# A change to a kernel

A Trainium2 kernel in raw Bass. Each change is traced through the code before it is run; then its result is given, and at the end why.

## The inputs

The reference program's inputs, by name, type and shape:

~~~text
x: float32 [64, 32, 512]
itok_Bx16_0_63: int32 [64, 16]
itok_B_207_1644: int32 [64]
itok_B_0_7: int32 [64]
itok_B_0_23: int32 [64]
itok_B_4_50: int32 [64]
L0_cond_Wq: float32 [4096, 512]
L0_cond_Wk: float32 [1024, 512]
L0_cond_Wv: float32 [1024, 512]
L0_cond_Wo: float32 [512, 4096]
L0_cond_q_norm_w: float32 [128]
L0_cond_k_norm_w: float32 [128]
L0_cond_k_cache: float32 [64, 32, 8, 128]
L0_cond_v_cache: float32 [64, 32, 8, 128]
L1_cond_W: float32 [512, 512]
L1_cond_Wr: float32 [8, 512]
L1_cond_A: float32 [8, 16, 512]
L1_cond_B: float32 [8, 512, 16]
L2_cond_W: float32 [512, 512]
L2_cond_b: float32 [512]
L2_cond_lora_As: float32 [32, 512, 16]
L2_cond_lora_Bs: float32 [32, 16, 512]
L3_cond_A: float32 [64, 512, 16]
L3_cond_B: float32 [64, 16, 512]
~~~

## The kernel

This version passes the check below. Parts that the changes do not touch are left out, as marked.

~~~python
from contextlib import ExitStack
import concourse.bass as bass
from concourse import mybir
from concourse.alu_op_type import AluOpType as ALU
ACT = mybir.ActivationFunctionType
AX = mybir.AxisListType
F32 = mybir.dt.float32
F32R = mybir.dt.float32r
I32 = mybir.dt.int32
U32 = mybir.dt.uint32
P = 128
B, S, D = 64, 32, 512
DC = D // P
TOK = B * S
TB = P // S
NT = TOK // P
HQ, HK, HD = 32, 8, 128
REP = HQ // HK
NPP, PSIZE, PAGES = 16, 32, 64
L = NPP * PSIZE
KEYS = L + S
KC = L // P
ROWS = REP * S
SLICE = 512
NQ, NK, NV = HQ * HD // SLICE, HK * HD // SLICE, HK * HD // SLICE
NSL = NQ + NK + NV
HS = SLICE // HD
HALF = HD // 2
SCALE = float(HD) ** -0.5
RMS_EPS = 1e-6
NEG = -1e30
OWN_KEY = -3.0e9
E, R1 = 8, 16
LANG_BIAS = 5.0
MOE_SCALING = 2.0
R2, LORA_SCALING = 16, 2.0
R3 = 16
TWO_PI_HI, TWO_PI_MID, TWO_PI_LO = 6.28125, 0.0019350051879882812, 3.0199157663446332e-07
ROUND = 12582912.0
PI_IN = 3.1415925
def at_least(engine, sem, value):
    if not (isinstance(value, int) and value <= 0):
        engine.wait_ge(sem, value)
def decoder(nc, x_t, x_rows, w_qkv, wo_t, q_norm_w, k_norm_w, inv_freq, k_pages, v_rows, block_table, seqlens,
            lang, slot2, slot3, w1_t, wr_a_t, b1_rows, w2_t, bias2, a2_rows, b2_rows, b3_rows, a3_rows, out):
    with ExitStack() as whole:
        def sem(name):
            return whole.enter_context(nc.semaphore(name))
        ident = whole.enter_context(nc.sbuf_tensor("ident", [P, P], F32))
        q_dram = nc.dram_tensor("q_spill", (B, HD, HQ * S), F32, kind="Internal").ap()
        k_dram = nc.dram_tensor("k_spill", (B, HD, HK * S), F32, kind="Internal").ap()
        v_dram = nc.dram_tensor("v_spill", (TOK, HK * HD), F32, kind="Internal").ap()
        o_dram = nc.dram_tensor("o_spill", (B, HD, HQ * S), F32, kind="Internal").ap()
        with ExitStack() as ctx:
            def sb(name, shape, dt=F32):
                return ctx.enter_context(nc.sbuf_tensor(name, shape, dt))
            seq_f = sb("seq_f", [P, B])
            pages = sb("pages", [P, B * NPP], I32)
            page_row = sb("page_row", [P, B * KC], I32)
            in_page_i = sb("in_page_i", [P, 1], I32)
            key_index = sb("key_index", [P, KEYS])
# ... lines 62 to 67 left out
def project(nc, sem, ident, seq_f, pages, page_row, in_page_i, key_index, x_t, w_qkv, q_norm_w, k_norm_w, inv_freq,
            block_table, seqlens, q_dram, k_dram, v_dram):
    MM_BANKS = 4
    QUARTER = 4
    PAIRS = NSL // 2
    PS = 2 * NT
    with ExitStack() as ctx:
        def sb(name, shape, dt=F32):
            return ctx.enter_context(nc.sbuf_tensor(name, shape, dt))
# ... lines 77 to 101 left out
        TRIG = NT * HALF
        def trig_view(ap):
            return ap.rearrange("p (t f) -> p t f", f=HALF)
# ... lines 105 to 110 left out
        acc = [ctx.enter_context(nc.psum_tensor(f"acc{i}", [P, SLICE], F32)) for i in range(MM_BANKS)]
        flip = [ctx.enter_context(nc.psum_tensor(f"flip{i}", [P, SLICE], F32)) for i in range(2)]
# ... lines 113 to 128 left out
        summed = sem("summed")
# ... lines 130 to 139 left out
        KIND = ["q"] * (NQ // 2) + ["k"] * (NK // 2) + ["v"] * (NV // 2)
        QKS = (NQ + NK) * NT
        def over_pairs(engine, emit):
            emit(0, "q", None)
            with engine.Fori(1, NQ // 2) as p:
                emit(p, "q", "q")
            for p in range(NQ // 2, PAIRS):
                emit(p, KIND[p], KIND[p - 1])
        with nc.Block() as block:
            @block.sync
            def _(sp):
                sp.dma_start(w_raw[:, 0], w_qkv[0]).then_inc(w_in[0], 16)
                sp.dma_start(x_raw[:, 0], x_t[0]).then_inc(x_in[0], 16)
                sp.dma_start(seq_i[:, :], seqlens.partition_broadcast(P)).then_inc(consts_in, 16)
                sp.dma_start(freq[:, :], inv_freq.partition_broadcast(P)).then_inc(consts_in, 16)
                sp.dma_start(norm_q[:, :], q_norm_w.partition_broadcast(P)).then_inc(consts_in, 16)
                sp.dma_start(norm_k[:, :], k_norm_w.partition_broadcast(P)).then_inc(consts_in, 16)
                sp.dma_start(pages[:, :], block_table.partition_broadcast(P)).then_inc(consts_in, 16)
                sp.dma_start(x_raw[:, 1], x_t[1]).then_inc(x_in[1], 16)
                sp.dma_start(w_raw[:, 1], w_qkv[1]).then_inc(w_in[1], 16)
                for q in range(2, NT // QUARTER):
                    sp.wait_ge(x_split, q - 1)
                    sp.dma_start(x_raw[:, q % 2], x_t[q]).then_inc(x_in[q % 2], 16)
                def emit(p, kind, before):
                    for par in range(2):
                        s = p * 2 + par
                        if kind != "v":
                            sp.wait_ge(w_split, DC * s + DC)
                            sp.dma_start(w_raw[:, par], w_qkv[bass.ds(s + 2, 1)].rearrange("a p c n -> (a p) c n")
                                         if not isinstance(s, int) else w_qkv[s + 2]).then_inc(w_in[par], 16)
                        for g in range(NT // QUARTER):
                            buf = stage[:, g % 2]
                            if kind == "v":
                                sp.wait_ge(staged_v, NT * s - QKS + QUARTER * (g + 1))
                                n = s - NQ - NK
                                dst = v_dram[g * QUARTER * P:(g + 1) * QUARTER * P, n * SLICE:(n + 1) * SLICE]
                                sp.dma_start(dst.rearrange("(t p) n -> p t n", p=P),
                                             buf.rearrange("p (t n) -> p t n", n=SLICE)).then_inc(stored[g % 2], 16)
                            else:
                                sp.wait_ge(staged_qk, NT * s + QUARTER * (g + 1))
                                to, n = (q_dram, s) if kind == "q" else (k_dram, s - NQ)
                                b0 = g * QUARTER * TB
                                dst = to[b0:b0 + QUARTER * TB, :, bass.ds(n * HS * S, HS * S)]
                                sp.dma_start(dst.rearrange("b d n -> d b n"),
                                             buf.rearrange("p (b n) -> p b n", n=HS * S)).then_inc(stored[g % 2], 16)
                over_pairs(sp, emit)
                for i in range(2):
                    sp.wait_ge(stored[i], 16 * NSL * (NT // QUARTER) // 2)
            @block.gpsimd
            def _(pool):
                nc.gpsimd.memset(ident[:, :], 0.0).then_inc(ident_done, 1)
                pool.wait_ge(ident_done, 1)
                nc.gpsimd.affine_select(out=ident[:, :], in_=ident[:, :], compare_op=ALU.not_equal, fill=1.0,
                                        base=0, pattern=[[-1, P]], channel_multiplier=1).then_inc(ident_done, 1)
                pool.wait_ge(ident_done, 2)
                for i in range(TB):
                    nc.gpsimd.iota(in_page_i[PSIZE * i:PSIZE * (i + 1), :], [[0, 1]], base=0, channel_multiplier=1)\
                        .then_inc(iota_done, 1)
                pool.wait_ge(iota_done, TB)
                nc.gpsimd.iota(key_i[:, :], [[1, L]], base=0, channel_multiplier=0).then_inc(iota_done, 1)
                def split(s, par, c):
                    nc.gpsimd.tensor_copy(w_hi[:, par, c], w_raw[:, par, c]).then_inc(w_hi_done, 1)
                    pool.wait_ge(w_hi_done, DC * s + c + 1)
                    nc.gpsimd.tensor_sub(w_lo[:, par, c], w_raw[:, par, c], w_hi[:, par, c].bitcast(F32))\
                        .then_inc(w_split, 1)
                pool.wait_ge(w_in[0], 16)
                for c in range(DC):
                    split(0, 0, c)
                pool.wait_ge(trig_done, 3)
                pool.wait_ge(consts_in, 16 * 5)
                def table(to, trig, w):
                    nc.gpsimd.tensor_mul(to, trig[:, :, :], w.unsqueeze(1).broadcast_to([P, NT, HALF]))\
                        .then_inc(tables_k, 1)
                table(straight["k"][:, :, 0:HALF], cos, norm_k[:, 0:HALF])
                table(straight["k"][:, :, HALF:HD], cos, norm_k[:, HALF:HD])
                table(crossed["k"][:, :, 0:HALF], nsin, norm_k[:, HALF:HD])
                table(crossed["k"][:, :, HALF:HD], sin, norm_k[:, 0:HALF])
                pool.wait_ge(tables_k, 4)
                pool.wait_ge(tables_q, 4)
                def emit(p, kind, before):
                    for j in range(PS):
                        n = p * PS + j
                        par, t = j // NT, j % NT
                        s = p * 2 + par + 1
                        splits = t in (3, 6, 9, 12) and not (kind == "v" and par == 1)
                        if splits and t == 3:
                            pool.wait_ge(w_in[1 - par], 16 * p + 16 if par == 0 else 16 * p + 32)
                            at_least(pool, mm_done, NT * (s - 1))
                        lag = kind if j >= 2 else before
                        if lag in ("q", "k"):
                            m, i = n - 2, j % 2
                            pool.wait_ge(drained, m + 1)
                            at_least(pool, roped_done, m - 1)
                            cr = crossed[lag]
                            for lo, hi in ((0, HALF), (HALF, 0)):
                                last = nc.gpsimd.tensor_mul(
                                    part_c[:, i, :, lo:lo + HALF], normed[:, i, :, hi:hi + HALF],
                                    cr[:, (j - 2) % NT, lo:lo + HALF].unsqueeze(1).broadcast_to([P, HS, HALF]))
                            last.then_inc(crossed_done, 1)
                        if splits:
                            split(s, 1 - par, t // 3 - 1)
                over_pairs(pool, emit)
            @block.scalar
            def _(act):
                for q in range(NT // QUARTER):
                    act.wait_ge(x_in[q % 2], 16 * (q // 2 + 1))
                    cols = slice(q * QUARTER * P, (q + 1) * QUARTER * P)
                    nc.scalar.activation(x_hi[:, :, cols], x_raw[:, q % 2], ACT.Copy).then_inc(x_hi_done, 1)
                    if q == 0:
                        act.wait_ge(angles_done, 1)
                        nc.scalar.activation(sin[:, :, :], reduced[:, :, :], ACT.Sin).then_inc(trig_done, 1)
                        nc.scalar.activation(nsin[:, :, :], reduced[:, :, :], ACT.Sin, scale=-1.0).then_inc(trig_done, 1)
                        act.wait_ge(angles_done, 2)
                        nc.scalar.activation(cos[:, :, :], angle[:, :, :], ACT.Sin).then_inc(trig_done, 1)
                def emit(p, kind, before):
                    for j in range(PS):
                        n = p * PS + j
                        lag, i = (kind if j >= 1 else before), (j - 1) % 2
                        if lag in ("q", "k"):
                            act.wait_ge(summed, n)
                            nc.scalar.activation(rms[:, i], sumsq[:, i], ACT.Sqrt, bias=eps[:, 0:1], scale=1.0 / HD)\
                                .then_inc(rooted, 1)
                        if kind != "v":
                            act.wait_ge(mm_done, n + 1)
                            nc.scalar.activation(squares[:, j % 2], acc[j % MM_BANKS][:, :].rearrange(
                                "p (h d) -> p h d", d=HD), ACT.Square).then_inc(squared, 1)
                        if lag in ("q", "k"):
                            act.wait_ge(rstd_done, n)
                            at_least(act, roped_done, n - 2)
                            for h in range(HS):
                                last = nc.scalar.activation(normed[:, i, h],
                                                            acc[(j - 1) % MM_BANKS][:, h * HD:(h + 1) * HD],
                                                            ACT.Copy, scale=rstd[:, i, h:h + 1])
                            last.then_inc(drained, 1)
                        if kind == "v":
                            act.wait_ge(mm_done, n + 1)
                            t = j % NT
                            if t % QUARTER == 0:
                                g = t // QUARTER
                                s = p * 2 + j // NT
                                act.wait_ge(stored[g % 2], 16 * (s * 2 + g // 2))
                            nc.scalar.activation(stage[:, (t // QUARTER) % 2, (t % QUARTER) * SLICE:(t % QUARTER + 1) * SLICE],
                                                 acc[j % MM_BANKS][:, :], ACT.Copy).then_inc(staged_v, 1)
                over_pairs(act, emit)
            @block.vector
            def _(dve):
                steps = [0]
                def link(ins):
                    steps[0] += 1
                    ins.then_inc(table_step, 1)
                    dve.wait_ge(table_step, steps[0])
# ... lines 291 to 300 left out
                link(nc.vector.tensor_tensor(angle[:, :, :], pos[:, :].unsqueeze(2).broadcast_to([P, NT, HALF]),
                                             freq[:, :].unsqueeze(1).broadcast_to([P, NT, HALF]), ALU.mult))
                def reduce(to, quarter, last):
                    link(nc.vector.tensor_scalar(turns[:, :, :], angle[:, :, :], 1.0 / 6.283185307179586, quarter,
                                                 ALU.mult, ALU.add))
# ... lines 306 to 322 left out
                def lower(q):
                    dve.wait_ge(x_hi_done, q + 1)
                    cols = slice(q * QUARTER * P, (q + 1) * QUARTER * P)
                    nc.vector.tensor_tensor(x_lo[:, :, cols], x_raw[:, q % 2], x_hi[:, :, cols].bitcast(F32),
                                            ALU.subtract).then_inc(x_split, 1)
                lower(0)
                dve.wait_ge(trig_done, 3)
# ... lines 330 to 337 left out
                dve.wait_ge(tables_q, 4)
                def emit(p, kind, before):
                    if kind == "k":
                        dve.wait_ge(tables_k, 4)
                    for j in range(PS):
                        n = p * PS + j
                        if (kind if j >= 1 else before) in ("q", "k"):
                            i = (j - 1) % 2
                            dve.wait_ge(rooted, n)
                            nc.vector.reciprocal(rstd[:, i], rms[:, i]).then_inc(rstd_done, 1)
                        if kind != "v":
                            dve.wait_ge(squared, n + 1)
                            nc.vector.tensor_reduce(sumsq[:, j % 2], squares[:, j % 2], AX.X, ALU.add).then_inc(summed, 1)
                        lag = kind if j >= 2 else before
                        if lag in ("q", "k"):
                            m, i, t = n - 2, j % 2, (j - 2) % NT
                            at_least(dve, roped_done, m)
                            dve.wait_ge(drained, m + 1)
                            nc.vector.tensor_tensor(part_s[:, :, :], normed[:, i],
                                                    straight[lag][:, t].unsqueeze(1).broadcast_to([P, HS, HD]),
                                                    ALU.mult).then_inc(straight_done, 1)
                            dve.wait_ge(straight_done, m + 1)
                            dve.wait_ge(crossed_done, m + 1)
                            at_least(dve, flipped, m - 1)
                            nc.vector.tensor_tensor(roped[:, i], part_s[:, :, :], part_c[:, i], ALU.add)\
                                .then_inc(roped_done, 1)
                        lag = kind if j >= 4 else before
                        if lag in ("q", "k"):
                            m, t = n - 4, (j - 4) % NT
                            dve.wait_ge(flipped, m + 1)
                            g, s2 = t // QUARTER, (p * 2 + (j - 4) // NT) * 2
                            if t % QUARTER == 0:
                                at_least(dve, stored[g % 2], 16 * (s2 + g // 2))
                            to = stage[:, g % 2, (t % QUARTER) * SLICE:(t % QUARTER + 1) * SLICE]
                            nc.vector.tensor_copy(to.rearrange("p (b h s) -> p b h s", h=HS, s=S),
                                                  flip[j % 2][:, :].rearrange("p (h b s) -> p b h s", h=HS, s=S))\
                                .then_inc(staged_qk, 1)
                over_pairs(dve, emit)
            @block.tensor
            def _(pe):
                pe.wait_ge(ident_done, 2)
                def emit(p, kind, before):
                    for j in range(PS):
                        n = p * PS + j
                        par, t = j // NT, j % NT
                        if t == 0:
                            pe.wait_ge(w_split, DC * (p * 2 + par) + DC)
                        if isinstance(p, int) and p == 0 and par == 0 and t % QUARTER == 0:
                            pe.wait_ge(x_split, t // QUARTER + 1)
                        if kind == "v":
                            if j < MM_BANKS:
                                pe.wait_ge(drained, n - MM_BANKS + 1)
                            else:
                                pe.wait_ge(staged_v, j - MM_BANKS + 1)
                        else:
                            at_least(pe, drained, n - MM_BANKS + 1)
                        bank = acc[j % MM_BANKS][:, :]
                        for c in range(DC):
                            toks = slice(t * P, (t + 1) * P)
                            pe.matmul(bank, x_hi[:, c, toks], w_hi[:, par, c], start=c == 0, stop=False)
                            pe.matmul(bank, x_hi[:, c, toks], w_lo[:, par, c], start=False, stop=False)
                            last = pe.matmul(bank, x_lo[:, c, toks], w_hi[:, par, c], start=False, stop=c == DC - 1)
                        last.then_inc(mm_done, 1)
                        lag = kind if j >= 3 else before
                        if lag in ("q", "k"):
                            m, i = n - 3, (j - 3) % 2
                            pe.wait_ge(roped_done, m + 1)
                            at_least(pe, staged_qk, m - 1)
                            for h in range(HS):
                                last = pe.transpose(flip[i][:, h * P:(h + 1) * P], roped[:, i, h], ident[:, :])
                            last.then_inc(flipped, 1)
                over_pairs(pe, emit)
def attend(nc, sem, ident, seq_f, pages, page_row, in_page_i, key_index, k_pages, v_rows, q_dram, k_dram, v_dram, o_dram):
    UNITS = 2 * HK
    PAIRS = B // 2
    SLOTS = NPP + 1
    CUT = 9 * PSIZE
    BANK = 512
    with ExitStack() as ctx:
        def sb(name, shape, dt=F32):
            return ctx.enter_context(nc.sbuf_tensor(name, shape, dt))
        def ps(name, shape):
            return ctx.enter_context(nc.psum_tensor(name, shape, F32))
        q_t = sb("q_t", [P, 2, HK, ROWS])
        k_t = sb("k_t", [P, 2, SLOTS, HK, PSIZE])
        v_c = sb("v_c", [P, 2, KC, HK * HD])
        v_own = sb("v_own", [S, 2, HK * HD])
        v_row = sb("v_row", [P, 2, KC], I32)
        past = sb("past", [P, KEYS])
        mask = sb("mask", [P, 2, KEYS])
        scores = sb("scores", [P, 2, KEYS])
        probs = sb("probs", [P, 2, KEYS])
        neg_max = sb("neg_max", [P, 2])
        row_sum = sb("row_sum", [P, 2])
        inv_sum = sb("inv_sum", [P, 2])
        p_t = sb("p_t", [P, 2, KC, ROWS])
        p_t_own = sb("p_t_own", [S, 2, ROWS])
        o_t = sb("o_t", [P, 2, HK, ROWS])
        s_banks = [ps(f"s_bank{i}", [P, 2 * BANK]) for i in range(2)]
        s_run = [x[:, BANK - CUT:BANK - CUT + KEYS] for x in s_banks]
        pt_a = ps("pt_a", [P, BANK])
        pt_b = ps("pt_b", [P, BANK])
        o_banks = [ps(f"o_bank{i}", [P, BANK]) for i in range(2)]
        qk_in = [sem("qk_in0"), sem("qk_in1")]
        v_in = [sem("v_in0"), sem("v_in1")]
        v_own_in = [sem("v_own_in0"), sem("v_own_in1")]
        v_named = sem("v_named")
        past_done = sem("past_done")
        scored = sem("scored")
        masked_in = sem("mask_built")
        masked = sem("masked")
        weighed = sem("weighed")
        inverted = sem("inverted")
        normed = sem("weights_normed")
        turned = sem("weights_turned")
        pt_a_out = sem("pt_a_out")
        pt_b_out = sem("pt_b_out")
        summed = sem("values_summed")
        o_out = sem("o_out")
        o_stored = [sem("o_stored0"), sem("o_stored1")]
        QK_DMAS = 2 + NPP
        def over_pairs(engine, emit, tail=None):
            emit(0, True)
            with engine.Fori(1, PAIRS) as p:
                emit(p, False)
            if tail:
                tail(PAIRS)
        with nc.Block() as block:
            @block.sync
            def _(sp):
                def store(p, par, b):
                    sp.wait_ge(o_out, b * HK + HK)
                    sp.dma_start(o_dram[bass.ds(b, 1)].rearrange("b d n -> (b d) n"),
                                 o_t[:, par].rearrange("p g n -> p (g n)")).then_inc(o_stored[par], 16)
                def emit(p, first):
                    for par in range(2):
                        b = p * 2 + par
                        at_least(sp, scored, (b - 1) * HK)
                        sp.dma_start(q_t[:, par].rearrange("p g n -> p (g n)"),
                                     q_dram[bass.ds(b, 1)].rearrange("b d n -> (b d) n")).then_inc(qk_in[par], 16)
                        sp.dma_start(k_t[:, par, NPP].rearrange("p g n -> p (g n)"),
                                     k_dram[bass.ds(b, 1)].rearrange("b d n -> (b d) n")).then_inc(qk_in[par], 16)
                        _, page = nc.values_load_multi_w_load_instructions(
                            pages[0:1, bass.ds(b * NPP, NPP)], engines=[mybir.EngineType.SP], min_val=0,
                            max_val=PAGES - 1, skip_runtime_bounds_check_because="the table names pages of the cache")
                        for i in range(NPP):
                            sp.dma_start(k_t[:, par, i].rearrange("p g n -> p (g n)"),
                                         k_pages[bass.ds(page[i], 1)].rearrange("b d n -> (b d) n"))\
                                .then_inc(qk_in[par], 16)
                        at_least(sp, summed, (b - 1) * HK)
                        sp.dma_start(v_own[:, par], v_dram[bass.ds(b * S, S), :]).then_inc(v_own_in[par], 16)
                        if not first:
                            store(p, par, b - 2)
                def tail(p):
                    for par in range(2):
                        store(p, par, p * 2 + par - 2)
                    for par in range(2):
                        sp.wait_ge(o_stored[par], 16 * PAIRS)
                over_pairs(sp, emit, tail)
            @block.gpsimd
            def _(pool):
                def emit(p, first):
                    for par in range(2):
                        b = p * 2 + par
                        at_least(pool, summed, (b - 1) * HK)
                        nc.gpsimd.tensor_add(v_row[:, par], page_row[:, bass.ds(b * KC, KC)],
                                             in_page_i[:, :].broadcast_to([P, KC])).then_inc(v_named, 1)
                        at_least(pool, masked_in, b)
                        pool.wait_ge(v_named, b + 1)
                        nc.gpsimd.tensor_sub(past[:, :], key_index[:, :],
                                             seq_f[:, bass.ds(b, 1)].broadcast_to([P, KEYS])).then_inc(past_done, 1)
                        for c in range(KC):
                            pool.indirect_dma_start(
                                out=v_c[:, par, c], out_offset=None, in_=v_rows[:, :],
                                in_offset=bass.IndirectOffsetOnAxis(ap=v_row[:, par, c:c + 1], axis=0))\
                                .then_inc(v_in[par], 16)
                over_pairs(pool, emit)
            @block.scalar
            def _(act):
                def pt_evacuate(n, i):
                    act.wait_ge(turned, n + 1)
                    at_least(act, summed, n - 1)
                    nc.scalar.activation(p_t[:, i, 2:4].rearrange("p c n -> p (c n)"), pt_b[:, 0:2 * ROWS], ACT.Copy)
                    nc.scalar.activation(p_t_own[:, i], pt_b[0:S, 2 * ROWS:3 * ROWS], ACT.Copy).then_inc(pt_b_out, 1)
                def o_evacuate(n, p, j):
                    par, g = (j // HK) % 2, j % HK
                    act.wait_ge(summed, n + 1)
                    if g == 0:
                        at_least(act, o_stored[par], p * 16)
                    nc.scalar.activation(o_t[:, par, g], o_banks[j % 2][:, 0:ROWS], ACT.Copy).then_inc(o_out, 1)
                def emit(p, first):
                    for j in range(UNITS):
                        n = p * UNITS + j
                        if not (first and j < 2):
                            pt_evacuate(n - 2, j % 2)
                        if not (first and j < 3):
                            o_evacuate(n - 3, p if j >= 3 else p - 1, (j - 3) % UNITS)
                        act.wait_ge(masked, n + 1)
                        at_least(act, turned, n - 1)
                        nc.scalar.activation(probs[:, j % 2], scores[:, j % 2], ACT.Exp, scale=-1.0,
                                             bias=neg_max[:, j % 2:j % 2 + 1],
                                             accum_out=row_sum[:, j % 2:j % 2 + 1]).then_inc(weighed, 1)
                def tail(p):
                    n = p * UNITS
                    for j in range(3):
                        if j < 2:
                            pt_evacuate(n + j - 2, j % 2)
                        o_evacuate(n + j - 3, p - 1, (j - 3) % UNITS)
                over_pairs(act, emit, tail)
            @block.vector
            def _(dve):
                def pt_evacuate(n, i):
                    dve.wait_ge(turned, n + 1)
                    at_least(dve, summed, n - 1)
                    nc.vector.tensor_copy(p_t[:, i, 0:2].rearrange("p c n -> p (c n)"), pt_a[:, 0:2 * ROWS])\
                        .then_inc(pt_a_out, 1)
                def invert(n, i):
                    dve.wait_ge(weighed, n + 1)
                    nc.vector.reciprocal(inv_sum[:, i:i + 1], row_sum[:, i:i + 1]).then_inc(inverted, 1)
                def normalise(n, i):
                    nc.vector.tensor_scalar(probs[:, i], probs[:, i], inv_sum[:, i:i + 1], None, ALU.mult)\
                        .then_inc(normed, 1)
                def emit(p, first):
                    for j in range(UNITS):
                        n = p * UNITS + j
                        par, g, i = j // HK, j % HK, j % 2
                        if not (first and j < 2):
                            pt_evacuate(n - 2, i)
                        if g == 0:
                            b = p * 2 + par
                            dve.wait_ge(past_done, b + 1)
                            nc.vector.tensor_scalar(mask[:, par], past[:, :], 0.0, NEG, ALU.is_ge, ALU.mult)\
                                .then_inc(masked_in, 1)
                            dve.wait_ge(masked_in, b + 1)
                        if not (first and j < 1):
                            invert(n - 1, 1 - i)
                            dve.wait_ge(inverted, n)
                            dve.wait_ge(scored, n + 1)
                            normalise(n - 1, 1 - i)
                        else:
                            dve.wait_ge(scored, n + 1)
                        nc.vector.tensor_tensor_reduce(out=scores[:, i], in0=s_run[i], in1=mask[:, par],
                                                       scale=-SCALE, scalar=3.0e38, op0=ALU.add, op1=ALU.min,
                                                       accum_out=neg_max[:, i:i + 1]).then_inc(masked, 1)
                def tail(p):
                    n = p * UNITS
                    pt_evacuate(n - 2, 0)
                    invert(n - 1, 1)
                    dve.wait_ge(inverted, n)
                    normalise(n - 1, 1)
                    pt_evacuate(n - 1, 1)
                over_pairs(dve, emit, tail)
            @block.tensor
            def _(pe):
                def score(n, p, j):
                    par, g, i = j // HK, j % HK, j % 2
                    if g == 0:
                        pe.wait_ge(qk_in[par], 16 * QK_DMAS * (p + 1))
                    at_least(pe, masked, n - 1)
                    pe.matmul(s_banks[i][:, BANK - CUT:BANK], q_t[:, par, g], k_t[:, par, 0:CUT // PSIZE, g],
                              start=True, stop=True)
                    pe.matmul(s_banks[i][:, BANK:BANK - CUT + KEYS], q_t[:, par, g], k_t[:, par, CUT // PSIZE:, g],
                              start=True, stop=True).then_inc(scored, 1)
                def weigh_values(n, p, j):
                    par, g, i = (j // HK) % 2, j % HK, j % 2
                    if g == 0:
                        pe.wait_ge(v_in[par], 16 * KC * (p + 1))
                        pe.wait_ge(v_own_in[par], 16 * (p + 1))
                    at_least(pe, o_out, n - 1)
                    pe.wait_ge(pt_a_out, n + 1)
                    o_bank = o_banks[i][:, 0:ROWS]
                    for c in range(KC):
                        if c == 2:
                            pe.wait_ge(pt_b_out, n + 1)
                        pe.matmul(o_bank, v_c[:, par, c, g * HD:(g + 1) * HD], p_t[:, i, c], start=c == 0, stop=False)
                    pe.matmul(o_bank, v_own[:, par, g * HD:(g + 1) * HD], p_t_own[:, i], start=False, stop=True)\
                        .then_inc(summed, 1)
                def turn(n, i):
                    pe.wait_ge(normed, n + 1)
                    at_least(pe, pt_a_out, n)
                    at_least(pe, pt_b_out, n)
                    for c in range(KC):
                        pe.transpose((pt_a, pt_b)[c // 2][:, (c % 2) * ROWS:(c % 2 + 1) * ROWS],
                                     probs[:, i, c * P:(c + 1) * P], ident[:, :])
                    pe.transpose(pt_b[0:S, 2 * ROWS:3 * ROWS], probs[:, i, L:KEYS], ident[:, :]).then_inc(turned, 1)
                def emit(p, first):
                    for j in range(UNITS):
                        n = p * UNITS + j
                        score(n, p, j)
                        if not (first and j < 2):
                            weigh_values(n - 2, p if j >= 2 else p - 1, (j - 2) % UNITS)
                        if not (first and j < 1):
                            turn(n - 1, (j - 1) % 2)
                def tail(p):
                    n = p * UNITS
                    weigh_values(n - 2, p - 1, UNITS - 2)
                    turn(n - 1, 1)
                    weigh_values(n - 1, p - 1, UNITS - 1)
                over_pairs(pe, emit, tail)
def finish(nc, sem, ident, o_dram, x_rows, wo_t, lang, slot2, slot3, w1_t, wr_a_t, b1_rows, w2_t, bias2,
           a2_rows, b2_rows, b3_rows, a3_rows, out):
    CH = 8
    NCH = HQ // CH
    ER = E * R1
    LOWS = TB * R2
    GATE_STEPS = 10
    assert R2 == R3
    with ExitStack() as ctx:
        def sb(name, shape, dt=F32):
            return ctx.enter_context(nc.sbuf_tensor(name, shape, dt))
        def ps(name, shape):
            return ctx.enter_context(nc.psum_tensor(name, shape, F32))
# ... lines 650 to 709 left out
        LAYERS = 3
        WO_PIECE = TB * CH * S // D
        WO_PIECES = HQ // WO_PIECE
        with nc.Block() as block:
            @block.sync
            def _(sp):
                for k in range(WO_PIECES):
# ... lines 717 to 719 left out
                    if k == NCH - 1:
                        for i, ids in enumerate((slot2, slot3)):
                            sp.dma_start(slots[0:1, :, i], ids.rearrange("(o t a) -> o t a", o=1, a=TB)).then_inc(slots_in, 16)
                        for a in range(TB):
                            sp.dma_start(lang_i[S * a:S * (a + 1), :], lang[a::TB].partition_broadcast(S),
                                         allow_slow_non_contiguous=True).then_inc(lang_in, 16)
                    if k == NCH:
                        sp.dma_start(w1[:, :, :], w1_t).then_inc(w_small_in, 16)
# ... lines 728 to 739 left out
                def load_x(t):
                    sp.dma_start(x_in[:, :], x_rows[bass.ds(t * P, P), :]).then_inc(x_rows_in, 16)
                def gather(t, i, wait):
                    rows_d, rows_u = (a2_rows, b3_rows)[i], (b2_rows, a3_rows)[i]
# ... lines 744 to 749 left out
                    for a in range(TB):
                        sp.dma_start(down[:, a].rearrange("p c r -> p (c r)"),
                                     rows_d[bass.ds(slot[a], 1)].rearrange("s p n -> (s p) n")).then_inc(down_in[i], 16)
                        sp.dma_start(up[R2 * a:R2 * (a + 1), :],
                                     rows_u[bass.ds(slot[a], 1)].rearrange("s r n -> (s r) n")).then_inc(up_in[i], 16)
                def store(t):
                    sp.wait_ge(x4_done, t + 1)
                    sp.dma_start(out[bass.ds(t * P, P), :], x4[:, :]).then_inc(out_stored, 16)
                for c in range(NCH):
                    load_chunk(0, c)
# ... lines 760 to 782 left out
            @block.gpsimd
            def _(pool):
                nc.gpsimd.iota(expert_i[:, :], [[1, E]], base=0, channel_multiplier=0).then_inc(expert_set, 1)
                for own in (own2, own3):
                    nc.gpsimd.memset(own[:, :, :], 0.0).then_inc(own_set, 1)
                pool.wait_ge(own_set, 2)
                for own, scale in ((own2, LORA_SCALING), (own3, 1.0)):
                    for a in range(TB):
                        nc.gpsimd.memset(own[S * a:S * (a + 1), a, :], scale).then_inc(own_set, 1)
                def add_bias(t):
                    pool.wait_ge(x2_done, t + 1)
                    nc.gpsimd.tensor_add(x2_bias[:, :], x2[:, :], bias[:, :]).then_inc(x2b_done, 1)
                pool.wait_ge(w_small_in, 16 * 5)
                with pool.Fori(0, NT) as t:
                    add_bias(t)
            @block.scalar
            def _(act):
                for k in range(WO_PIECES):
                    act.wait_ge(raw_in[k % NCH], 16 * (k // NCH + 1))
                    nc.scalar.activation(wo_hi[:, k * WO_PIECE:(k + 1) * WO_PIECE, :],
                                         raw[:, k % NCH].rearrange("p (h n) -> p h n", n=D), ACT.Copy).then_inc(wo_hi_done, 1)
                def upper(t, c):
                    k = t * NCH + c
                    act.wait_ge(raw_in[c], 16 * (WO_PIECES // NCH) + 16 * t + 16)
                    at_least(act, chunk_done, k - 1)
                    nc.scalar.activation(o_hi[:, c % 2].rearrange("p h (b s) -> p b h s", s=S),
                                         raw[:, c].rearrange("p (b h s) -> p b h s", b=TB, s=S), ACT.Copy)\
                        .then_inc(o_hi_done, 1)
                def x_turn_out(t, layer):
                    act.wait_ge(x_turned, t * LAYERS + layer + 1)
                    nc.scalar.activation(x_t[:, :, :].rearrange("p c n -> p (c n)"), turn[:, :], ACT.Copy).then_inc(xt_out, 1)
                def low_turn_out(t, layer):
                    rows = ER if layer == 0 else LOWS
                    act.wait_ge(low_turned, t * LAYERS + layer + 1)
                    nc.scalar.activation(low_t[0:rows, :], turn[0:rows, 0:P], ACT.Copy).then_inc(low_out, 1)
                def chain(t, ahead, beyond):
                    if ahead:
                        upper(t + 1, 1)
                    x_turn_out(t, 0)
                    act.wait_ge(gap_done, t + 1)
                    nc.scalar.activation(ratio[:, :], gap[:, :], ACT.Exp).then_inc(ratio_done, 1)
                    low_turn_out(t, 0)
                    if ahead:
                        upper(t + 1, 2)
                    x_turn_out(t, 1)
                    low_turn_out(t, 1)
                    if ahead:
                        upper(t + 1, 3)
                    x_turn_out(t, 2)
                    low_turn_out(t, 2)
                    if beyond:
                        upper(t + 2, 0)
                for c in range(NCH):
                    upper(0, c)
                upper(1, 0)
                with act.Fori(0, NT - 2) as t:
                    chain(t, True, True)
                chain(NT - 2, True, False)
                chain(NT - 1, False, False)
            @block.vector
            def _(dve):
# ... lines 844 to 854 left out
                def lower(t, c):
                    k = t * NCH + c
                    dve.wait_ge(o_hi_done, k + 1)
                    nc.vector.tensor_tensor(o_lo[:, c % 2].rearrange("p h (b s) -> p b h s", s=S),
                                            raw[:, c].rearrange("p (b h s) -> p b h s", b=TB, s=S),
                                            o_hi[:, c % 2].bitcast(F32).rearrange("p h (b s) -> p b h s", s=S),
                                            ALU.subtract).then_inc(o_split, 1)
                def chain(t, ahead, beyond):
                    links = [0]
                    def link(ins):
                        links[0] += 1
                        ins.then_inc(gate_step, 1)
                        dve.wait_ge(gate_step, t * GATE_STEPS + links[0])
# ... lines 868 to 937 left out
                    def fill(n):
                        if ahead:
                            heads(t + 1, at[0], at[0] + n)
                            at[0] += n
# ... lines 942 to 978 left out
def kernel(**inputs):
# ... lines 980 to 983 left out
    def chunked(w):
        return w.T.reshape(DC, P, -1).transpose(1, 0, 2)
# ... lines 986 to 1015 left out
    args = [nc.dram_tensor(f"in_{k}", v.shape, mybir.dt.from_np(v.dtype), kind="ExternalInput").ap()
            for k, v in arrays.items()]
    out = nc.dram_tensor("out_x", (TOK, D), F32, kind="ExternalOutput").ap()
# ... lines 1019 to 1022 left out
~~~

## The check

Each version is built for the chip and then run in the instruction-level simulator with its race detector on. The run must end, and the outputs must be finite and agree with the reference within bounds. A version can fail by a data race, a semaphore race, a deadlock, NaN or inf, wrong values, a read of memory that it has not written, or a refusal by the build. The simulator fills memory that was never written with NaN and refuses most reads of bytes that still belong to an earlier tile.

## Change 1, to the kernel above

~~~diff
--- before.py
+++ after.py
@@ -420,6 +420,10 @@
             return ctx.enter_context(nc.psum_tensor(name, shape, F32))
         q_t = sb("q_t", [P, 2, HK, ROWS])
         k_t = sb("k_t", [P, 2, SLOTS, HK, PSIZE])
+        q_hi = sb("q_hi", [P, HK, ROWS], F32R)
+        q_lo = sb("q_lo", [P, HK, ROWS], F32R)
+        k_hi = sb("k_hi", [P, HK, KEYS], F32R)
+        k_lo = sb("k_lo", [P, HK, KEYS], F32R)
         v_c = sb("v_c", [P, 2, KC, HK * HD])
         v_own = sb("v_own", [S, 2, HK * HD])
         v_row = sb("v_row", [P, 2, KC], I32)
@@ -442,6 +446,8 @@
         v_in = [sem("v_in0"), sem("v_in1")]
         v_own_in = [sem("v_own_in0"), sem("v_own_in1")]
         v_named = sem("v_named")
+        q_hi_done, q_split = sem("q_hi_done"), sem("q_split")
+        k_hi_done, k_split = sem("k_hi_done"), sem("k_split")
         past_done = sem("past_done")
         scored = sem("scored")
         masked_in = sem("mask_built")
@@ -456,62 +462,83 @@
         o_out = sem("o_out")
         o_stored = [sem("o_stored0"), sem("o_stored1")]
         QK_DMAS = 2 + NPP
-        def over_pairs(engine, emit, tail=None):
-            emit(0, True)
-            with engine.Fori(1, PAIRS) as p:
-                emit(p, False)
-            if tail:
-                tail(PAIRS)
+        QH = HK // 2
+        GATHER_AT = 2
+        def over_pairs(engine, emit, tail):
+            emit(0, True, False)
+            with engine.Fori(1, PAIRS - 1) as p:
+                emit(p, False, False)
+            emit(PAIRS - 1, False, True)
+            tail(PAIRS)
         with nc.Block() as block:
             @block.sync
             def _(sp):
-                def store(p, par, b):
+                def load_qk(b, p, par):
+                    at_least(sp, k_split, (b - 1) * HK)
+                    sp.dma_start(k_t[:, par, NPP].rearrange("p g n -> p (g n)"),
+                                 k_dram[bass.ds(b, 1)].rearrange("b d n -> (b d) n")).then_inc(qk_in[par], 16)
+                    _, page = nc.values_load_multi_w_load_instructions(
+                        pages[0:1, bass.ds(b * NPP, NPP)], engines=[mybir.EngineType.SP], min_val=0,
+                        max_val=PAGES - 1, skip_runtime_bounds_check_because="the table names pages of the cache")
+                    for i in range(NPP):
+                        sp.dma_start(k_t[:, par, i].rearrange("p g n -> p (g n)"),
+                                     k_pages[bass.ds(page[i], 1)].rearrange("b d n -> (b d) n"))\
+                            .then_inc(qk_in[par], 16)
+                    at_least(sp, q_split, (b - 1) * 2)
+                    sp.dma_start(q_t[:, par].rearrange("p g n -> p (g n)"),
+                                 q_dram[bass.ds(b, 1)].rearrange("b d n -> (b d) n")).then_inc(qk_in[par], 16)
+                def load_v_own(b, par):
+                    at_least(sp, summed, (b - 1) * HK)
+                    sp.dma_start(v_own[:, par], v_dram[bass.ds(b * S, S), :]).then_inc(v_own_in[par], 16)
+                def store(b, par):
                     sp.wait_ge(o_out, b * HK + HK)
                     sp.dma_start(o_dram[bass.ds(b, 1)].rearrange("b d n -> (b d) n"),
                                  o_t[:, par].rearrange("p g n -> p (g n)")).then_inc(o_stored[par], 16)
-                def emit(p, first):
+                def emit(p):
                     for par in range(2):
                         b = p * 2 + par
-                        at_least(sp, scored, (b - 1) * HK)
-                        sp.dma_start(q_t[:, par].rearrange("p g n -> p (g n)"),
-                                     q_dram[bass.ds(b, 1)].rearrange("b d n -> (b d) n")).then_inc(qk_in[par], 16)
-                        sp.dma_start(k_t[:, par, NPP].rearrange("p g n -> p (g n)"),
-                                     k_dram[bass.ds(b, 1)].rearrange("b d n -> (b d) n")).then_inc(qk_in[par], 16)
-                        _, page = nc.values_load_multi_w_load_instructions(
-                            pages[0:1, bass.ds(b * NPP, NPP)], engines=[mybir.EngineType.SP], min_val=0,
-                            max_val=PAGES - 1, skip_runtime_bounds_check_because="the table names pages of the cache")
-                        for i in range(NPP):
-                            sp.dma_start(k_t[:, par, i].rearrange("p g n -> p (g n)"),
-                                         k_pages[bass.ds(page[i], 1)].rearrange("b d n -> (b d) n"))\
-                                .then_inc(qk_in[par], 16)
-                        at_least(sp, summed, (b - 1) * HK)
-                        sp.dma_start(v_own[:, par], v_dram[bass.ds(b * S, S), :]).then_inc(v_own_in[par], 16)
-                        if not first:
-                            store(p, par, b - 2)
-                def tail(p):
-                    for par in range(2):
-                        store(p, par, p * 2 + par - 2)
-                    for par in range(2):
-                        sp.wait_ge(o_stored[par], 16 * PAIRS)
-                over_pairs(sp, emit, tail)
+                        early = isinstance(b, int)
+                        load_qk(b, p, par)
+                        if not (early and b < 1):
+                            load_v_own(b - 1, 1 - par)
+                        if not (early and b < 3):
+                            store(b - 3, 1 - par)
+                emit(0)
+                emit(1)
+                with sp.Fori(2, PAIRS) as p:
+                    emit(p)
+                load_v_own(B - 1, 1)
+                for b in range(B - 3, B):
+                    store(b, b % 2)
+                for par in range(2):
+                    sp.wait_ge(o_stored[par], 16 * PAIRS)
             @block.gpsimd
             def _(pool):
-                def emit(p, first):
-                    for par in range(2):
-                        b = p * 2 + par
-                        at_least(pool, summed, (b - 1) * HK)
-                        nc.gpsimd.tensor_add(v_row[:, par], page_row[:, bass.ds(b * KC, KC)],
-                                             in_page_i[:, :].broadcast_to([P, KC])).then_inc(v_named, 1)
-                        at_least(pool, masked_in, b)
-                        pool.wait_ge(v_named, b + 1)
-                        nc.gpsimd.tensor_sub(past[:, :], key_index[:, :],
-                                             seq_f[:, bass.ds(b, 1)].broadcast_to([P, KEYS])).then_inc(past_done, 1)
-                        for c in range(KC):
-                            pool.indirect_dma_start(
-                                out=v_c[:, par, c], out_offset=None, in_=v_rows[:, :],
-                                in_offset=bass.IndirectOffsetOnAxis(ap=v_row[:, par, c:c + 1], axis=0))\
-                                .then_inc(v_in[par], 16)
-                over_pairs(pool, emit)
+                def gather_values(b, par):
+                    at_least(pool, summed, (b - 1) * HK)
+                    nc.gpsimd.tensor_add(v_row[:, par], page_row[:, bass.ds(b * KC, KC)],
+                                         in_page_i[:, :].broadcast_to([P, KC])).then_inc(v_named, 1)
+                    at_least(pool, masked_in, b)
+                    pool.wait_ge(v_named, b + 1)
+                    nc.gpsimd.tensor_sub(past[:, :], key_index[:, :],
+                                         seq_f[:, bass.ds(b, 1)].broadcast_to([P, KEYS])).then_inc(past_done, 1)
+                    for c in range(KC):
+                        pool.indirect_dma_start(
+                            out=v_c[:, par, c], out_offset=None, in_=v_rows[:, :],
+                            in_offset=bass.IndirectOffsetOnAxis(ap=v_row[:, par, c:c + 1], axis=0))\
+                            .then_inc(v_in[par], 16)
+                def emit(p):
+                    for j in range(UNITS):
+                        par, g = j // HK, j % HK
+                        if g == GATHER_AT:
+                            gather_values(p * 2 + par, par)
+                        pool.wait_ge(k_hi_done, p * UNITS + j + 1)
+                        nc.gpsimd.tensor_sub(k_lo[:, g].rearrange("p (s t) -> p s t", t=PSIZE), k_t[:, par, :, g],
+                                             k_hi[:, g].bitcast(F32).rearrange("p (s t) -> p s t", t=PSIZE))\
+                            .then_inc(k_split, 1)
+                emit(0)
+                with pool.Fori(1, PAIRS) as p:
+                    emit(p)
             @block.scalar
             def _(act):
                 def pt_evacuate(n, i):
@@ -525,7 +552,20 @@
                     if g == 0:
                         at_least(act, o_stored[par], p * 16)
                     nc.scalar.activation(o_t[:, par, g], o_banks[j % 2][:, 0:ROWS], ACT.Copy).then_inc(o_out, 1)
-                def emit(p, first):
+                def split_keys(b, p, par, g):
+                    if g == 0:
+                        act.wait_ge(qk_in[par], 16 * QK_DMAS * (p + 1))
+                    nc.scalar.activation(k_hi[:, g].rearrange("p (s t) -> p s t", t=PSIZE), k_t[:, par, :, g], ACT.Copy)\
+                        .then_inc(k_hi_done, 1)
+                def split_queries(par, h):
+                    heads = slice(h * QH, h * QH + QH)
+                    nc.scalar.activation(q_hi[:, heads], q_t[:, par, heads], ACT.Copy).then_inc(q_hi_done, 1)
+                def emit(p, first, last):
+                    if first:
+                        for g in range(HK):
+                            split_keys(0, 0, 0, g)
+                            if g % QH == 0:
+                                split_queries(0, g // QH)
                     for j in range(UNITS):
                         n = p * UNITS + j
                         if not (first and j < 2):
@@ -537,6 +577,11 @@
                         nc.scalar.activation(probs[:, j % 2], scores[:, j % 2], ACT.Exp, scale=-1.0,
                                              bias=neg_max[:, j % 2:j % 2 + 1],
                                              accum_out=row_sum[:, j % 2:j % 2 + 1]).then_inc(weighed, 1)
+                        par, g = j // HK, j % HK
+                        if not (last and par == 1):
+                            split_keys(p * 2 + par + 1, p + par, 1 - par, g)
+                            if g % QH == QH - 1:
+                                split_queries(1 - par, g // QH)
                 def tail(p):
                     n = p * UNITS
                     for j in range(3):
@@ -557,12 +602,25 @@
                 def normalise(n, i):
                     nc.vector.tensor_scalar(probs[:, i], probs[:, i], inv_sum[:, i:i + 1], None, ALU.mult)\
                         .then_inc(normed, 1)
-                def emit(p, first):
+                def split_queries(b, par, h):
+                    heads = slice(h * QH, h * QH + QH)
+                    dve.wait_ge(q_hi_done, b * 2 + h + 1)
+                    nc.vector.tensor_tensor(q_lo[:, heads], q_t[:, par, heads], q_hi[:, heads].bitcast(F32), ALU.subtract)\
+                        .then_inc(q_split, 1)
+                def emit(p, first, last):
+                    if first:
+                        split_queries(0, 0, 0)
+                        split_queries(0, 0, 1)
                     for j in range(UNITS):
                         n = p * UNITS + j
                         par, g, i = j // HK, j % HK, j % 2
                         if not (first and j < 2):
                             pt_evacuate(n - 2, i)
+                        if g in (QH, 0) and not (first and j == 0) and not (last and j > HK):
+                            if g:
+                                split_queries(p * 2 + par + 1, 1 - par, 0)
+                            else:
+                                split_queries(p * 2 + par, par, 1)
                         if g == 0:
                             b = p * 2 + par
                             dve.wait_ge(past_done, b + 1)
@@ -591,13 +649,15 @@
             def _(pe):
                 def score(n, p, j):
                     par, g, i = j // HK, j % HK, j % 2
-                    if g == 0:
-                        pe.wait_ge(qk_in[par], 16 * QK_DMAS * (p + 1))
+                    if g % QH == 0:
+                        pe.wait_ge(q_split, (p * 2 + par) * 2 + g // QH + 1)
+                    pe.wait_ge(k_split, n + 1)
                     at_least(pe, masked, n - 1)
-                    pe.matmul(s_banks[i][:, BANK - CUT:BANK], q_t[:, par, g], k_t[:, par, 0:CUT // PSIZE, g],
-                              start=True, stop=True)
-                    pe.matmul(s_banks[i][:, BANK:BANK - CUT + KEYS], q_t[:, par, g], k_t[:, par, CUT // PSIZE:, g],
-                              start=True, stop=True).then_inc(scored, 1)
+                    for bank, keys in ((slice(BANK - CUT, BANK), slice(0, CUT)),
+                                       (slice(BANK, BANK - CUT + KEYS), slice(CUT, KEYS))):
+                        for k, (q, kk) in enumerate(((q_hi, k_hi), (q_hi, k_lo), (q_lo, k_hi))):
+                            last = pe.matmul(s_banks[i][:, bank], q[:, g], kk[:, g, keys], start=k == 0, stop=k == 2)
+                    last.then_inc(scored, 1)
                 def weigh_values(n, p, j):
                     par, g, i = (j // HK) % 2, j % HK, j % 2
                     if g == 0:
@@ -620,7 +680,7 @@
                         pe.transpose((pt_a, pt_b)[c // 2][:, (c % 2) * ROWS:(c % 2 + 1) * ROWS],
                                      probs[:, i, c * P:(c + 1) * P], ident[:, :])
                     pe.transpose(pt_b[0:S, 2 * ROWS:3 * ROWS], probs[:, i, L:KEYS], ident[:, :]).then_inc(turned, 1)
-                def emit(p, first):
+                def emit(p, first, last):
                     for j in range(UNITS):
                         n = p * UNITS + j
                         score(n, p, j)
~~~

### Trace

1. The diff, hunk by hunk.
   - New SBUF buffers in F32R: q_hi and q_lo `[P, HK, ROWS]`, k_hi and k_lo `[P, HK, KEYS]`, single-buffered over batches.
   - New semaphores q_hi_done, q_split, k_hi_done, k_split.
   - over_pairs peels the last pair and always calls tail.
   - SP: load_qk, load_v_own (one batch late) and store (three batches late) replace the old emit.
   - Pool: the gather moves to g == 2, and each unit gets a k_lo subtraction.
   - ACT: k_hi per unit and q_hi per half batch, for the next batch.
   - DVE: q_lo per half.
   - PE: score waits on the splits and issues three matmuls per bank.

2. Space per partition. Attend held 8192 (q_t) + 34816 (k_t) + 32768 (v_c) + 8192 (v_own) + 2176 + 3·4352 + 4096 + 1024 + 8192, plus small tensors, about 112.6 kB. The additions are 2·4096 + 2·17408 = 43008 B. With about 8 kB of outer tensors the total is about 164 kB, far below 208 KiB.

3. Shapes and operands. `k_t[:, par, :, g]` is [P, 17, 32], and k_hi[:, g] viewed with t=32 is the same, so key index = slot·32 + t as before. CUT = 288 and KEYS = 544. Bank slices 224:512 and 512:768 take keys 0:288 and 288:544; each matmul stays in one 2 KiB bank. Both operands of all three products are F32R, as in project. `start=k == 0` falls once per bank, and the two groups lie in different banks. The Trainium skill's PSUM page says the first matmul clears bits only in its own bank, so the second group leaves the first alone. The products hi·hi + hi·lo + lo·hi drop only lo·lo, which is tiny. Pool touches only SBUF here.

4. Counts of k_hi_done and k_split. ACT's prologue writes g = 0..7 of batch 0, giving 1..8. Unit n then adds batch b+1, head g, which is count n+9. Pool at unit n waits `k_hi_done, p * UNITS + j + 1`: 1 at n=0, 9 at n=8. The last pair skips par 1, so the total is 8 + 504 = 512, and Pool's last wait is 512. PE waits `k_split, n + 1`. All agree.

5. Can ACT overwrite k_hi[:, g] while it is being read? At unit n ACT has passed `act.wait_ge(masked, n + 1)`. DVE raised that after `scored, n + 1`, and scored rides on the last of the six matmuls. PE had waited `k_split, n + 1`, so Pool's read is finished too. Pool's rewrite of k_lo follows that new k_hi_done and is ordered after the same matmuls.

6. Query halves. q_hi_done: the prologue gives 1 (after g=0) and 2 (after g=4). Batch 1 gives 3 at unit 3 and 4 at unit 7. DVE waits b·2+h+1: 1 and 2 first, 3 at j=4, 4 at j=8. In the middle, p=5 has j=0 for batch 10 half 1, j=4 for batch 11 half 0, j=8 for batch 11 half 1, and j=12 for batch 12 half 0. In the last pair j=0, 4, 8 run and j=12 is excluded, ending at q_split 128. PE's waits are 2b+1 at g=0 and 2b+2 at g=4. Rewriting heads 0..3 of q_hi follows masked for g=3, hence those scores, and before them PE's q_split wait covering DVE's read. q_lo heads 0..3 are rewritten after the new q_hi_done, so after the same scores. The second half follows g=7 likewise.

7. Input slots. load_qk(b) waits `k_split, (b - 1) * HK` and `q_split, (b - 1) * 2`: batches 0..b-2 fully split. Each k_split follows ACT's read through k_hi_done, and q_split does so likewise. ACT's wait for batch b+1 uses p+par: b=1 gives qk_in[1] ≥ 288, b=2 gives qk_in[0] ≥ 576. QK_DMAS = 18 and load_qk issues 1+16+1. Could the next round's increments satisfy an earlier wait early? Batch b+2's loads start only after all batch b key splits, which follow ACT's full-count wait. DVE and Pool read q_t and k_t behind ACT's semaphores, so DMA completion reaches them.

8. v_own, v_c and stores. load_v_own(b-1, 1-par) waits summed ≥ (b-2)·8, so batch b-3, the slot's previous user, is done. Batch 63 is loaded after the loop. store(b-3, 1-par) has the right parity: batch 0 at b=3, batch 60 at b=63, then 61, 62, 63. Each parity gets 32 stores, as the final wait 16·PAIRS asks. The gather keeps its summed, masked_in and v_named waits, so v_row and past are free before rewriting.

9. Does a cycle arise from the late issues? ACT at unit 8b, after exp, needs load_qk(b+1). Its q_split ≥ 2b comes at DVE unit 8(b-1), and its k_split ≥ 8b after ACT unit 8(b-1)-1. Ahead of it on SP sits store(b-3), needing o_out ≥ 8(b-2), met at ACT unit 8(b-2)+2. No cycle there. load_v_own(b) is needed at PE unit 8b+2 and sits behind load_qk(b+1), which is free by then. ACT's o_evacuate of batch b at unit 8b+3 needs store(b-2), which sits behind load_v_own(b), whose summed ≥ 8(b-1) comes at PE unit 8(b-1)+1.

10. Pool. gather(b) blocks k_split of (b,2) onward. It needs summed ≥ 8(b-1), produced at PE unit 8(b-1)+1, whose own k_split belongs to batch b-1 and is already behind Pool. past_done b+1 is needed at DVE unit 8b; Pool reaches that gather after k_hi (b,0) and (b,1), written at ACT units 8(b-1) and 8(b-1)+1. At batch 0 these come from the prologue.

11. DVE at g=4 waits for ACT's half after exp at g=3. ACT there needs masked for g=3, already raised by DVE, and turned ≥ n-1 and summed counts from earlier PE units whose evacuations DVE has done. At the end, ACT's unit 507 needs o_stored for batch 61; SP's tail stores it once o_out ≥ 496, met at ACT unit 498. The chain runs out.

12. Builder-side residue: page loads are now unrolled for four static batches plus two in the loop, where before it was two plus two. How many registers live at once is not shown; each set is used only within its own load_qk.

13. Weighing. No fault was found. The riskiest new access is ACT's overwrite of single-buffered k_hi[:, g] for the next batch, closed by `act.wait_ge(masked, n + 1)` together with PE's `pe.wait_ge(k_split, n + 1)`. The forecast is a pass, with small risk left in register use and in the long chain of waits.

Verdict before the run: it passes the check (chance of passing: 88 in 100).

### Result

The version passed the check.

## Why change 1 passed

A near version failed with a data race:

~~~text
RaceCondition: Single-core race (core 0)
WRITE(q_t) without proper synchronization with prior op READ(q_t) which is DVE instruction #836, but this WRITE is only synchronized with DVE instructions through #835. The current op is SDMA packets on HWDGE queue of SP (qSPDynamicHW) engines 0,1,2,3,4,5,6,7,8,9,10,11,12,13,14,15 (#106 on engine 0).
Prior Instruction I-7316 : DVE TensorTensor wait:S[q_hi_done]>=1 out=[dt.float32r@q_lo_set:[[1024, 128], [1, 512]]] in=[dt.float32@q_t_set:[[2048, 128], [1, 512]], dt.float32@q_hi_set:[[1024, 128], [1, 512]]] op=AluOpType.subtract  update:S[q_split]++1
[cut]
~~~

From that version to this one:

~~~diff
--- before.py
+++ after.py
@@ -476,6 +476,4 @@
                 def load_qk(b, p, par):
                     at_least(sp, k_split, (b - 1) * HK)
-                    sp.dma_start(q_t[:, par].rearrange("p g n -> p (g n)"),
-                                 q_dram[bass.ds(b, 1)].rearrange("b d n -> (b d) n")).then_inc(qk_in[par], 16)
                     sp.dma_start(k_t[:, par, NPP].rearrange("p g n -> p (g n)"),
                                  k_dram[bass.ds(b, 1)].rearrange("b d n -> (b d) n")).then_inc(qk_in[par], 16)
@@ -487,4 +485,7 @@
                                      k_pages[bass.ds(page[i], 1)].rearrange("b d n -> (b d) n"))\
                             .then_inc(qk_in[par], 16)
+                    at_least(sp, q_split, (b - 1) * 2)
+                    sp.dma_start(q_t[:, par].rearrange("p g n -> p (g n)"),
+                                 q_dram[bass.ds(b, 1)].rearrange("b d n -> (b d) n")).then_inc(qk_in[par], 16)
                 def load_v_own(b, par):
                     at_least(sp, summed, (b - 1) * HK)
~~~

The easiest place to break is the reload of `q_t`. The q_t slot now has two readers, ACT for `q_hi` and DVE for `q_lo`, and PE's scores no longer read it. For batch 2 in slot 0, `at_least(sp, k_split, (b - 1) * HK)` asks for 8. Pool raises `k_split` after ACT's `k_hi_done`, and that chain says nothing of DVE's subtraction.

The near version issued the q load under that wait alone. Its message names `WRITE(q_t)` from SP against `READ(q_t)` by I-7316, the TensorTensor with `wait:S[q_hi_done]>=1` and `update:S[q_split]++1`: batch 0, first half. The write is likely batch 2's load.

This version moves the q load last and puts `at_least(sp, q_split, (b - 1) * 2)` before it. For batch 2 that is 2, so both halves of batch 0 have been subtracted; each subtraction waited for `q_hi_done`, so ACT's reads are finished too. The rule comes from the message and the code: an overwriting DMA must be ordered after every reader of the slot, on each engine.

On a chip. No chip run of this version is shown, and a pass in the simulator leaves that open.

The trace in hindsight. The forecast was right. Step 7 decided it: it quotes both `k_split, (b - 1) * HK` and `q_split, (b - 1) * 2` and orders the DVE and ACT reads before the reload. Recounted: 43008 bytes added, 8 + 504 = 512 key splits, 128 query splits, waits of 288 and 576, 32 stores per parity, `o_out` 496 met at ACT unit 498. Step 13 named `k_hi` the riskiest access, while the near version broke at `q_t`. Step 12 left register use open, since the decisive facts are not printed; the completed build and run settle that for this version, and the run also settles the wait cycles of steps 9 to 11.

To carry over. When a change puts split copies between a DMA-filled slot and its old reader, list every engine that now reads the slot and check that the reload waits on a semaphore raised after each of those reads.
